# A change to a kernel

A Trainium2 kernel in Tile. Each change is traced through the code before it is run; then its result is given, and at the end why.

## The kernel

This version passes the check below.

~~~python
from contextlib import ExitStack
import concourse.bass as bass
import concourse.tile as tile
from concourse import mybir
from concourse._compat import with_exitstack
from concourse.ap import dram_disjoint_views
from concourse.masks import make_identity, make_upper_triangular
F32 = mybir.dt.float32
I32 = mybir.dt.int32
AF = mybir.ActivationFunctionType
ALU = mybir.AluOpType
AX = mybir.AxisListType
PSUM = bass.MemoryType.PSUM
DRAM = bass.MemoryType.DRAM
P = 128
CH = 512
LN_EPS = 1e-5
NORM_EPS_SQ = 1e-24
LOWEST = -3.0e38
LOG1P = (
    1.0, -0.4999989, 0.33329666, -0.24951167, 0.19661018,
    -0.15263274, 0.105329506, -0.056269526, 0.019487686, -0.0031639994,
)
@with_exitstack
def scan_moe_kernel(
    ctx: ExitStack,
    tc: tile.TileContext,
    x: bass.AP,
    means: bass.AP,
    prompt_wT: bass.AP,
    x_proj_wT: bass.AP,
    dt_wT: bass.AP,
    dt_bias: bass.AP,
    a_logs: bass.AP,
    ds_: bass.AP,
    w_gate: bass.AP,
    w1: bass.AP,
    w3: bass.AP,
    w2: bass.AP,
    out: bass.AP,
):
    nc = tc.nc
    B, L, D = x.shape
    K = means.shape[0]
    NS = prompt_wT.shape[1]
    R = dt_wT.shape[0]
    E, _, H = w1.shape
    J = L // P
    ND = D // P
    NH = H // P
    NCH = L // CH
    JC = CH // P
    XP = R + 2 * NS
    assert K == E == 8 and R == 32 and L % CH == 0 and H == CH
    cst = ctx.enter_context(tc.tile_pool(name="cst", bufs=1))
    tok = ctx.enter_context(tc.tile_pool(name="tok", bufs=6))
    sml = ctx.enter_context(tc.tile_pool(name="sml", bufs=1))
    prep = ctx.enter_context(tc.tile_pool(name="prep", bufs=2))
    scn = ctx.enter_context(tc.tile_pool(name="scn", bufs=2))
    wts = ctx.enter_context(tc.tile_pool(name="wts", bufs=2))
    ffn = ctx.enter_context(tc.tile_pool(name="ffn", bufs=2))
    ps_h = ctx.enter_context(tc.tile_pool(name="ps_h", bufs=2, space=PSUM))
    ps_y = ctx.enter_context(tc.tile_pool(name="ps_y", bufs=2, space=PSUM))
    ps_m = ctx.enter_context(tc.tile_pool(name="ps_m", bufs=2, space=PSUM))
    dram = ctx.enter_context(tc.tile_pool(name="dram", bufs=1, space=DRAM))
    acc = [cst.tile([P, J, D], F32, name=f"acc{b}") for b in range(B)]
    xnT = [cst.tile([P, ND, L], F32, name=f"xnT{b}") for b in range(B)]
    pe = [cst.tile([P, J, E], F32, name=f"pe{b}") for b in range(B)]
    pos = [cst.tile([P, J], I32, name=f"pos{b}") for b in range(B)]
    first = [cst.tile([K, 1], F32, name=f"first{b}") for b in range(B)]
    last = [cst.tile([K, 1], F32, name=f"last{b}") for b in range(B)]
    xs_d = [nc.dram_tensor(f"xs{b}", [L, D], F32, kind="Internal").ap() for b in range(B)]
    ys_d = [dram.tile([L, D], F32, name=f"ys{b}") for b in range(B)]
    bc_d = [
        [dram.tile([2 * NS, CH], F32, name=f"bc{b}_{c}") for c in range(NCH)] for b in range(B)
    ]
    def load_x(b: int):
        rows = x[b].rearrange("(p j) d -> p j d", j=J)
        for j0 in range(0, J, JC):
            nc.sync.dma_start(acc[b][:, j0 : j0 + JC, :], rows[:, j0 : j0 + JC, :])
    load_x(0)
    ident = cst.tile([P, P], F32, name="ident")
    make_identity(nc, ident)
    before = cst.tile([P, P], F32, name="before")
    make_upper_triangular(nc, before, val=1.0, diag=False)
    ones = cst.tile([P, P], F32, name="ones")
    nc.vector.memset(ones, 1.0)
    idx_l = cst.tile([P, J, K], F32, name="idx_l")
    nc.gpsimd.iota(
        idx_l, pattern=[[0, J], [1, K]], base=-K, channel_multiplier=0,
        allow_small_or_imprecise_dtypes=True,
    )
    idx_m = cst.tile([P, K, J], F32, name="idx_m")
    nc.gpsimd.iota(
        idx_m, pattern=[[1, K], [0, J]], base=-K, channel_multiplier=0,
        allow_small_or_imprecise_dtypes=True,
    )
    keep = cst.tile([P, K, J], F32, name="keep")
    nc.vector.memset(keep, 1.0)
    nc.vector.memset(keep[:, :, 0:1], 0.0)
    mrow = scn.tile([K, D], F32, tag="da", name="mrow")
    nc.sync.dma_start(mrow, means)
    rhs16 = cst.tile([P, ND, K + E], F32, name="rhs16")
    nc.sync.dma_start(rhs16[:, :, K:], w_gate.rearrange("(h p) e -> p h e", p=P))
    pwT = cst.tile([P, ND, NS], F32, name="pwT")
    nc.sync.dma_start(pwT, prompt_wT.rearrange("(h p) s -> p h s", p=P))
    xpT = cst.tile([P, ND, XP], F32, name="xpT")
    nc.sync.dma_start(xpT, x_proj_wT.rearrange("(h p) c -> p h c", p=P))
    dtT = cst.tile([R, D], F32, name="dtT")
    nc.sync.dma_start(dtT, dt_wT)
    bias = cst.tile([P, ND], F32, name="bias")
    nc.sync.dma_start(bias, dt_bias)
    dcol = cst.tile([P, ND], F32, name="dcol")
    nc.sync.dma_start(dcol, ds_)
    na = cst.tile([P, ND, NS], F32, name="na")
    nc.sync.dma_start(na, a_logs)
    load_x(1)
    def rsqrt(r, v, shape):
        s = sml.tile(shape, F32, tag="rs_s", name="rs_s")
        nc.scalar.activation(s, v, AF.Sqrt)
        nc.vector.reciprocal(r, s)
        t = sml.tile(shape, F32, tag="rs_t", name="rs_t")
        nc.vector.tensor_mul(t, v, r)
        nc.vector.tensor_mul(t, t, r)
        nc.vector.tensor_scalar(t, t, -0.5, 1.5, ALU.mult, ALU.add)
        nc.vector.tensor_mul(r, r, t)
    msq = cst.tile([K, 1], F32, name="msq")
    mjunk = scn.tile([K, D], F32, tag="hs", name="mjunk")
    nc.scalar.activation(mjunk, mrow, AF.Square, accum_out=msq)
    nc.vector.tensor_scalar_max(msq, msq, NORM_EPS_SQ)
    mr = cst.tile([K, 1], F32, name="mr")
    rsqrt(mr, msq, [K, 1])
    mn = scn.tile([K, D], F32, tag="bu", name="mn")
    nc.vector.tensor_scalar(mn, mrow, mr, None, ALU.mult)
    mT = cst.tile([P, ND, K], F32, name="mT")
    for h in range(ND):
        pt = ps_m.tile([P, 2, K], F32, tag="m", name="pt_m")
        nc.tensor.transpose(pt[:, 0, :], mn[:, h * P : (h + 1) * P], ident[:K, :K])
        nc.tensor.transpose(pt[:, 1, :], mrow[:, h * P : (h + 1) * P], ident[:K, :K])
        nc.vector.tensor_copy(rhs16[:, h, 0:K], pt[:, 0, :])
        nc.vector.tensor_copy(mT[:, h, :], pt[:, 1, :])
    cp = cst.tile([K, XP], F32, name="cp")
    nc.vector.memset(cp, 0.0)
    pc = ps_m.tile([K, NS], F32, tag="m", name="pc")
    for h in range(ND):
        nc.tensor.matmul(pc, lhsT=mT[:, h, :], rhs=pwT[:, h, :], start=h == 0, stop=h == ND - 1)
    nc.vector.tensor_copy(cp[:, R + NS :], pc)
    def over(v, last_dim):
        return v.unsqueeze(2).to_broadcast([P, v.shape[1], last_dim])
    def first_of_max(v, tag):
        m = sml.tile([P, J], F32, tag=f"m{tag}", name="fm_m")
        nc.vector.tensor_reduce(m, v, AX.X, ALU.max)
        c = sml.tile([P, J, K], F32, tag="fm_c", name="fm_c")
        nc.vector.tensor_tensor(c, v, over(m, K), ALU.is_equal)
        nc.vector.tensor_mul(c, c, idx_l)
        i = sml.tile([P, J], F32, tag=f"i{tag}", name="fm_i")
        nc.vector.tensor_reduce(i, c, AX.X, ALU.min)
        return m, i
    def prepare_tokens(b: int):
        nm = sml.tile([P, J], F32, tag="nm", name="nm")
        ve = sml.tile([P, J], F32, tag="ve", name="ve")
        for j0 in range(0, J, JC):
            nj = nm[:, j0 : j0 + JC]
            nc.vector.tensor_reduce(nj, acc[b][:, j0 : j0 + JC, :], AX.X, ALU.add)
            nc.vector.tensor_scalar_mul(nj, nj, -1.0 / D)
            for j in range(j0, j0 + JC):
                junk = scn.tile([P, D], F32, tag="hs", name="junk")
                nc.scalar.activation(
                    junk, acc[b][:, j, :], AF.Square, bias=nm[:, j : j + 1],
                    accum_out=ve[:, j : j + 1],
                )
        nc.vector.tensor_scalar(ve, ve, 1.0 / D, LN_EPS, ALU.mult, ALU.add)
        rstd = sml.tile([P, J], F32, tag="rstd", name="rstd")
        rsqrt(rstd, ve, [P, J])
        ssq = sml.tile([P, J], F32, tag="ssq", name="ssq")
        xns = []
        for j0 in range(0, J, JC):
            xn = tok.tile([P, JC, D], F32, tag="tok", name="xn")
            xns.append(xn)
            for i in range(JC):
                j = j0 + i
                nc.vector.tensor_scalar(
                    xn[:, i, :], acc[b][:, j, :], nm[:, j : j + 1], rstd[:, j : j + 1],
                    ALU.add, ALU.mult,
                )
                junk = scn.tile([P, D], F32, tag="hs", name="junk")
                nc.scalar.activation(junk, xn[:, i, :], AF.Square, accum_out=ssq[:, j : j + 1])
            for h in range(ND):
                pt = ps_m.tile([P, JC, P], F32, tag="m", name="pt_x")
                for i in range(JC):
                    nc.tensor.transpose(pt[:, i, :], xn[:, i, h * P : (h + 1) * P], ident)
                to = xnT[b][:, h, j0 * P : (j0 + JC) * P]
                if h:
                    nc.scalar.copy(to, pt.rearrange("p i t -> p (i t)"))
                else:
                    nc.vector.tensor_copy(to, pt.rearrange("p i t -> p (i t)"))
        psc = ps_m.tile([P, J, K + E], F32, tag="m", name="psc")
        for j in range(J):
            for h in range(ND):
                nc.tensor.matmul(
                    psc[:, j, :], lhsT=xnT[b][:, h, j * P : (j + 1) * P], rhs=rhs16[:, h, :],
                    start=h == 0, stop=h == ND - 1,
                )
        sc = sml.tile([P, J, K], F32, tag="sc", name="sc")
        lg = sml.tile([P, J, E], F32, tag="lg", name="lg")
        nc.vector.tensor_scalar_max(ssq, ssq, NORM_EPS_SQ)
        rn = sml.tile([P, J], F32, tag="rn", name="rn")
        rsqrt(rn, ssq, [P, J])
        nc.vector.tensor_tensor(sc, psc[:, :, 0:K], over(rn, K), ALU.mult)
        nc.vector.tensor_copy(lg, psc[:, :, K:])
        _, bk = first_of_max(sc, "b")
        oh = sml.tile([P, K, J], F32, tag="oh", name="oh")
        nc.vector.tensor_tensor(
            oh, idx_m, bk.unsqueeze(1).to_broadcast([P, K, J]), ALU.is_equal
        )
        cum = sml.tile([P, K, J], F32, tag="cum", name="cum")
        nc.vector.tensor_tensor_scan(
            cum.rearrange("p k j -> p (k j)"), keep.rearrange("p k j -> p (k j)"),
            oh.rearrange("p k j -> p (k j)"), 0.0, ALU.mult, ALU.add,
        )
        tot = sml.tile([P, K], F32, tag="tot", name="tot")
        nc.vector.tensor_copy(tot, cum[:, :, J - 1])
        pn = ps_m.tile([P, 2 * K + 2], F32, tag="m", name="pn")
        nc.tensor.matmul(pn[:, 0:K], lhsT=before, rhs=tot, start=True, stop=True)
        nc.tensor.matmul(pn[:, K : 2 * K], lhsT=ones, rhs=tot, start=True, stop=True)
        nc.tensor.matmul(
            pn[0:K, 2 * K : 2 * K + 1], lhsT=tot, rhs=ones[:, 0:1], start=True, stop=True
        )
        cnt = sml.tile([P, K], F32, tag="cnt", name="cnt")
        nc.vector.tensor_copy(cnt, pn[:, K : 2 * K])
        base = sml.tile([P, K], F32, tag="base", name="base")
        nc.vector.tensor_tensor_scan(base, ones[:, 0:K], cnt, 0.0, ALU.mult, ALU.add)
        nc.vector.tensor_sub(base, base, cnt)
        nc.vector.scalar_tensor_tensor(base, base, -1.0, pn[:, 0:K], ALU.add, ALU.add)
        cntT = sml.tile([K, 1], F32, tag="cntT", name="cntT")
        nc.vector.tensor_copy(cntT, pn[0:K, 2 * K : 2 * K + 1])
        po = ps_m.tile([K, 1], F32, tag="m", name="po")
        nc.tensor.matmul(po, lhsT=before[0:K, 0:K], rhs=cntT, start=True, stop=True)
        nc.vector.tensor_copy(first[b], po)
        nc.vector.tensor_add(last[b], first[b], cntT)
        nc.vector.tensor_tensor(cum, cum, over(base, J), ALU.add)
        nc.vector.tensor_mul(cum, cum, oh)
        posf = sml.tile([P, J], F32, tag="posf", name="posf")
        nc.vector.tensor_reduce(posf, cum.rearrange("p k j -> p j k"), AX.X, ALU.add)
        nc.vector.tensor_copy(pos[b], posf)
        for j, view in enumerate(dram_disjoint_views(xs_d[b], J)):
            nc.gpsimd.indirect_dma_start(
                out=view, out_offset=bass.IndirectOffsetOnAxis(ap=pos[b][:, j : j + 1], axis=0),
                in_=xns[j // JC][:, j % JC, :], in_offset=None,
            )
        m1, i1 = first_of_max(lg, "1")
        oh1 = sml.tile([P, J, E], F32, tag="oh1", name="oh1")
        nc.vector.tensor_tensor(oh1, idx_l, over(i1, E), ALU.is_equal)
        nc.vector.scalar_tensor_tensor(lg, oh1, LOWEST, lg, ALU.mult, ALU.add)
        m2, i2 = first_of_max(lg, "2")
        oh2 = sml.tile([P, J, E], F32, tag="oh2", name="oh2")
        nc.vector.tensor_tensor(oh2, idx_l, over(i2, E), ALU.is_equal)
        nc.vector.tensor_sub(m2, m2, m1)
        e2 = sml.tile([P, J], F32, tag="e2", name="e2")
        nc.scalar.activation(e2, m2, AF.Exp)
        p1 = sml.tile([P, J], F32, tag="p1", name="p1")
        nc.vector.tensor_scalar_add(p1, e2, 1.0)
        nc.vector.reciprocal(p1, p1)
        nc.vector.tensor_mul(e2, e2, p1)
        nc.vector.tensor_tensor(oh1, oh1, over(p1, E), ALU.mult)
        nc.vector.tensor_tensor(oh2, oh2, over(e2, E), ALU.mult)
        nc.vector.tensor_add(pe[b], oh1, oh2)
    for b in range(B):
        prepare_tokens(b)
    nc.scalar.activation(na, na, AF.Exp)
    nc.vector.tensor_scalar_mul(na, na, -1.0)
    def prepare_scan(b: int, c: int):
        xs = tok.tile([P, JC, D], F32, tag="tok", name="xs")
        nc.sync.dma_start(
            xs, xs_d[b][c * CH : (c + 1) * CH, :].rearrange("(i p) d -> p i d", p=P)
        )
        u = prep.tile([P, ND, CH], F32, tag="u", name="u")
        for h in range(ND):
            pt = ps_m.tile([P, JC, P], F32, tag="m", name="pt_u")
            for i in range(JC):
                nc.tensor.transpose(pt[:, i, :], xs[:, i, h * P : (h + 1) * P], ident)
            nc.scalar.copy(u[:, h, :], pt.rearrange("p i t -> p (i t)"))
        at = prep.tile([K, CH], F32, tag="e", name="at", bufs=1)
        nc.gpsimd.iota(
            at, pattern=[[1, CH]], base=c * CH, channel_multiplier=0,
            allow_small_or_imprecise_dtypes=True,
        )
        member = prep.tile([K, CH], F32, tag="r", name="member", bufs=1)
        nc.vector.tensor_scalar(member, at, first[b], None, ALU.is_ge)
        nc.vector.scalar_tensor_tensor(member, at, last[b], member, ALU.is_lt, ALU.mult)
        px = ps_m.tile([XP, CH], F32, tag="m", name="px")
        for h in range(ND):
            nc.tensor.matmul(px, lhsT=xpT[:, h, :], rhs=u[:, h, :], start=h == 0, stop=False)
        nc.tensor.matmul(px, lhsT=cp, rhs=member, start=False, stop=True)
        xd = prep.tile([XP, CH], F32, tag="xd", name="xd")
        nc.scalar.copy(xd, px)
        nc.sync.dma_start(bc_d[b][c], xd[R:XP, :])
        dl = prep.tile([P, ND, CH], F32, tag="dl", name="dl")
        for h in range(ND):
            pd = ps_m.tile([P, CH], F32, tag="m", name="pd")
            nc.tensor.matmul(
                pd, lhsT=dtT[:, h * P : (h + 1) * P], rhs=xd[0:R, :], start=True, stop=True
            )
            e = prep.tile([P, CH], F32, tag="e", name="e", bufs=1)
            nc.scalar.activation(e, pd, AF.Abs, bias=bias[:, h : h + 1])
            nc.scalar.activation(e, e, AF.Exp, scale=-1.0)
            r = prep.tile([P, CH], F32, tag="r", name="r", bufs=1)
            nc.scalar.activation(r, pd, AF.Relu, bias=bias[:, h : h + 1])
            d = dl[:, h, :]
            nc.vector.tensor_scalar(d, e, LOG1P[-1], None, ALU.mult)
            for k in LOG1P[-2::-1]:
                nc.vector.scalar_tensor_tensor(d, d, k, e, ALU.add, ALU.mult)
            nc.vector.tensor_add(d, d, r)
        du = prep.tile([P, ND, CH], F32, tag="du", name="du")
        nc.vector.tensor_mul(du, dl, u)
        for h in range(ND):
            nc.scalar.activation(u[:, h, :], u[:, h, :], AF.Copy, scale=dcol[:, h : h + 1])
        return u, dl, du
    carry = cst.tile([P, NS, ND], F32, name="carry")
    def scan_state(b: int, c: int, n: int, y, dl, du):
        bc = scn.tile([P, 2, CH], F32, tag="bc", name="bc", bufs=3)
        nc.sync.dma_start(
            bc, bc_d[b][c].rearrange("(t n) l -> n t l", t=2)[n].partition_broadcast(P)
        )
        for h in range(ND):
            da = scn.tile([P, CH], F32, tag="da", name="da")
            nc.scalar.activation(da, dl[:, h, :], AF.Exp, scale=na[:, h, n : n + 1])
            bu = scn.tile([P, CH], F32, tag="bu", name="bu")
            nc.vector.tensor_mul(bu, du[:, h, :], bc[:, 0, :])
            hs = scn.tile([P, CH], F32, tag="hs", name="hs")
            start = carry[:, n, h : h + 1] if c else 0.0
            nc.vector.tensor_tensor_scan(hs, da, bu, start, ALU.mult, ALU.add)
            if c < NCH - 1:
                nc.scalar.copy(carry[:, n, h : h + 1], hs[:, CH - 1 : CH])
            hc = scn.tile([P, CH], F32, tag="hc", name="hc")
            nc.gpsimd.tensor_mul(hc, hs, bc[:, 1, :])
            nc.gpsimd.tensor_add(y[:, h, :], y[:, h, :], hc)
    def finish_scan(b: int, c: int, y):
        yt = tok.tile([P, JC, D], F32, tag="tok", name="yt")
        for i0 in range(0, JC, 2):
            pt = ps_m.tile([P, 2, D], F32, tag="m", name="pt_y")
            for i in range(2):
                for h in range(ND):
                    nc.tensor.transpose(
                        pt[:, i, h * P : (h + 1) * P],
                        y[:, h, (i0 + i) * P : (i0 + i + 1) * P], ident,
                    )
            nc.scalar.copy(yt[:, i0 : i0 + 2, :], pt)
        nc.sync.dma_start(
            ys_d[b][c * CH : (c + 1) * CH, :].rearrange("(i p) d -> p i d", p=P), yt
        )
    out_rows = [out[b].rearrange("(p j) d -> p j d", j=J) for b in range(B)]
    def add_scan(b: int, j0: int):
        yg = tok.tile([P, JC, D], F32, tag="tok", name="yg")
        for i in range(JC):
            nc.gpsimd.indirect_dma_start(
                out=yg[:, i, :], out_offset=None, in_=ys_d[b],
                in_offset=bass.IndirectOffsetOnAxis(ap=pos[b][:, j0 + i : j0 + i + 1], axis=0),
            )
        to = acc[b][:, j0 : j0 + JC, :]
        nc.gpsimd.tensor_add(to, to, yg)
    weights = {}
    def load_weights(e: int):
        t1 = wts.tile([P, ND, H], F32, tag="w1", name="w1_sb")
        nc.sync.dma_start(t1, w1[e].rearrange("(h p) f -> p h f", p=P))
        t3 = wts.tile([P, ND, H], F32, tag="w3", name="w3_sb")
        nc.sync.dma_start(t3, w3[e].rearrange("(h p) f -> p h f", p=P))
        t2 = wts.tile([P, NH, D], F32, tag="w2", name="w2_sb")
        nc.sync.dma_start(t2, w2[e].rearrange("(h p) d -> p h d", p=P))
        weights[e] = t1, t3, t2
    def expert_up(e: int, b: int, j0: int):
        t1, t3, _ = weights[e]
        g = ffn.tile([P, NH, CH], F32, tag="g", name="g")
        for f in range(NH):
            p1 = ps_h.tile([P, CH], F32, tag="h1", name="p1_ps")
            p3 = ps_h.tile([P, CH], F32, tag="h3", name="p3_ps")
            for w, p in ((t1, p1), (t3, p3)):
                for h in range(ND):
                    nc.tensor.matmul(
                        p, lhsT=w[:, h, f * P : (f + 1) * P],
                        rhs=xnT[b][:, h, j0 * P : j0 * P + CH], start=h == 0, stop=h == ND - 1,
                    )
            t = ffn.tile([P, CH], F32, tag="t", name="t_sb")
            nc.scalar.activation(t, p1, AF.Tanh, scale=0.5)
            nc.vector.scalar_tensor_tensor(t, t, 1.0, p1, ALU.add, ALU.mult)
            nc.vector.scalar_tensor_tensor(g[:, f, :], t, 0.5, p3, ALU.mult, ALU.mult)
        return g
    def expert_down(e: int, b: int, j0: int, g):
        t2 = weights[e][2]
        for i0 in range(0, JC, 2):
            py = ps_y.tile([P, 2, D], F32, tag="y", name="py")
            for i in range(2):
                for f in range(NH):
                    nc.tensor.matmul(
                        py[:, i, :], lhsT=g[:, f, (i0 + i) * P : (i0 + i + 1) * P],
                        rhs=t2[:, f, :], start=f == 0, stop=f == NH - 1,
                    )
            for i in range(2):
                j = j0 + i0 + i
                nc.vector.scalar_tensor_tensor(
                    acc[b][:, j, :], py[:, i, :], pe[b][:, j, e : e + 1], acc[b][:, j, :],
                    ALU.mult, ALU.add,
                )
    def store(b: int, j0: int):
        nc.sync.dma_start(out_rows[b][:, j0 : j0 + JC, :], acc[b][:, j0 : j0 + JC, :])
    blocks = [(b, j0) for b in range(B) for j0 in range(0, J, JC)]
    units = [(e, b, j0) for e in range(E) for b, j0 in blocks]
    scanned = [False] * B
    expert_done = set()
    pending = []
    def unit_down():
        (e, b, j0), g = pending.pop()
        expert_down(e, b, j0, g)
        if e == E - 1:
            expert_done.add((b, j0))
            if scanned[b]:
                store(b, j0)
    def unit():
        e, b, j0 = units.pop(0)
        if (b, j0) == blocks[0] and e + 1 < E:
            load_weights(e + 1)
        g = expert_up(e, b, j0)
        if pending:
            unit_down()
        pending.append(((e, b, j0), g))
    load_weights(0)
    pieces = [(b, c) for b in range(B) for c in range(NCH)]
    n_slots, n_units, done, slot = len(pieces) * NS, len(units) - 4, 0, 0
    ready = prepare_scan(*pieces[0])
    for k, (b, c) in enumerate(pieces):
        y, dl, du = ready
        for n in range(NS):
            scan_state(b, c, n, y, dl, du)
            slot += 1
            while done * n_slots < slot * n_units:
                unit()
                done += 1
            if n == NS // 2 and k + 1 < len(pieces):
                ready = prepare_scan(*pieces[k + 1])
        finish_scan(b, c, y)
        if c == NCH - 1:
            for j0 in range(0, J, JC):
                add_scan(b, j0)
                if (b, j0) in expert_done:
                    store(b, j0)
            scanned[b] = True
    while units:
        unit()
    unit_down()
def kernel(
    L0_attn_x, L0_attn_means, L0_attn_prompt_weight, L0_attn_x_proj_weight,
    L0_attn_dt_projs_weight, L0_attn_dt_projs_bias, L0_attn_A_logs, L0_attn_Ds,
    L0_ffn_w_gate, L0_ffn_w1, L0_ffn_w3, L0_ffn_w2,
):
    import numpy as np
    import concourse.bacc as bacc
    from concourse.bass_utils import run_bass_kernel_spmd
    def columns(v):
        v = np.asarray(v)
        return v.reshape(-1, P, *v.shape[1:]).swapaxes(0, 1)
    ins = {
        "x": L0_attn_x,
        "means": L0_attn_means,
        "prompt_wT": np.asarray(L0_attn_prompt_weight).T,
        "x_proj_wT": np.asarray(L0_attn_x_proj_weight).T,
        "dt_wT": np.asarray(L0_attn_dt_projs_weight).T,
        "dt_bias": columns(L0_attn_dt_projs_bias),
        "a_logs": columns(L0_attn_A_logs),
        "ds": columns(L0_attn_Ds),
        "w_gate": L0_ffn_w_gate,
        "w1": L0_ffn_w1,
        "w3": L0_ffn_w3,
        "w2": L0_ffn_w2,
    }
    ins = {f"in_{k}_dram": np.ascontiguousarray(v) for k, v in ins.items()}
    nc = bacc.Bacc("TRN2", target_bir_lowering=False, num_devices=1)
    args = [
        nc.dram_tensor(k, v.shape, mybir.dt.from_np(v.dtype), kind="ExternalInput").ap()
        for k, v in ins.items()
    ]
    shape = ins["in_x_dram"].shape
    args.append(nc.dram_tensor("out_0_dram", shape, F32, kind="ExternalOutput").ap())
    with tile.TileContext(nc) as tc:
        scan_moe_kernel(tc, *args)
    r = run_bass_kernel_spmd(nc, [ins], core_ids=[0])
    return r.results[0]["out_0_dram"]
~~~

## The check

Each version is built for the chip and then run in the instruction-level simulator with its race detector on. The run must end, and the outputs must be finite and agree with the reference within bounds. A version can fail by a data race, a semaphore race, a deadlock, NaN or inf, wrong values, a read of memory that it has not written, or a refusal by the build. The simulator fills memory that was never written with NaN and refuses most reads of bytes that still belong to an earlier tile. Tile gives a tile its slot at its first write; tiles of one tag take their slots in the order in which the code first writes them, while other ready work may be reordered; a deadlock over slots is found when the kernel is built. The race detector takes semaphore waits and drains, with what follows from them, as order. Queue order serves between TensorE's matmuls and transposes, except in the row-tile case below; on another engine it does not order a compute instruction's write after an earlier compute instruction's read, whatever the distance. It also counts as data races, when nothing orders them, two engines on one PSUM bank and 32-partition quadrant, reads included; two matmuls from different row tiles of one tiling mode into one bank and quadrant; and two Pool instructions in which different Q7 cores both read or both write the same 16 partitions, the cores being counted from each operand's start partition. A wait on an engine's compute instruction covers its earlier compute instructions. Most reads of SBUF or PSUM bytes last written under another tensor's name are refused, padding included.

## Change 1, to the kernel above

~~~diff
--- before.py
+++ after.py
@@ -34,9 +34,7 @@
     a_logs: bass.AP,
     ds_: bass.AP,
     w_gate: bass.AP,
-    w1: bass.AP,
-    w3: bass.AP,
-    w2: bass.AP,
+    w_all: bass.AP,
     out: bass.AP,
 ):
     nc = tc.nc
@@ -44,16 +42,21 @@
     K = means.shape[0]
     NS = prompt_wT.shape[1]
     R = dt_wT.shape[0]
-    E, _, H = w1.shape
+    E = w_gate.shape[1]
+    H = w_all.shape[2] // (3 * D // P)
     J = L // P
     ND = D // P
     NH = H // P
     NCH = L // CH
     JC = CH // P
     XP = R + 2 * NS
+    TS = 256
+    TI = TS // P
+    NT = (2 * B * L - E) // TS + E
+    BJ = B * J
     assert K == E == 8 and R == 32 and L % CH == 0 and H == CH
     cst = ctx.enter_context(tc.tile_pool(name="cst", bufs=1))
-    tok = ctx.enter_context(tc.tile_pool(name="tok", bufs=6))
+    tok = ctx.enter_context(tc.tile_pool(name="tok", bufs=9))
     sml = ctx.enter_context(tc.tile_pool(name="sml", bufs=1))
     prep = ctx.enter_context(tc.tile_pool(name="prep", bufs=2))
     scn = ctx.enter_context(tc.tile_pool(name="scn", bufs=2))
@@ -64,12 +67,16 @@
     ps_m = ctx.enter_context(tc.tile_pool(name="ps_m", bufs=2, space=PSUM))
     dram = ctx.enter_context(tc.tile_pool(name="dram", bufs=1, space=DRAM))
     acc = [cst.tile([P, J, D], F32, name=f"acc{b}") for b in range(B)]
-    xnT = [cst.tile([P, ND, L], F32, name=f"xnT{b}") for b in range(B)]
-    pe = [cst.tile([P, J, E], F32, name=f"pe{b}") for b in range(B)]
+    lg_all = cst.tile([P, BJ, E], F32, name="lg_all")
+    prob = [cst.tile([P, BJ], F32, name=f"prob{k}") for k in range(2)]
+    slot = [cst.tile([P, BJ], I32, name=f"slot{k}") for k in range(2)]
+    tile_e = cst.tile([P, NT], I32, name="tile_e")
     pos = [cst.tile([P, J], I32, name=f"pos{b}") for b in range(B)]
     first = [cst.tile([K, 1], F32, name=f"first{b}") for b in range(B)]
     last = [cst.tile([K, 1], F32, name=f"last{b}") for b in range(B)]
     xs_d = [nc.dram_tensor(f"xs{b}", [L, D], F32, kind="Internal").ap() for b in range(B)]
+    xg_d = nc.dram_tensor("xg", [NT * TS, D], F32, kind="Internal").ap()
+    yg_d = dram.tile([NT * TS, D], F32, name="yg")
     ys_d = [dram.tile([L, D], F32, name=f"ys{b}") for b in range(B)]
     bc_d = [
         [dram.tile([2 * NS, CH], F32, name=f"bc{b}_{c}") for c in range(NCH)] for b in range(B)
@@ -85,9 +92,9 @@
     make_upper_triangular(nc, before, val=1.0, diag=False)
     ones = cst.tile([P, P], F32, name="ones")
     nc.vector.memset(ones, 1.0)
-    idx_l = cst.tile([P, J, K], F32, name="idx_l")
+    idx_l = cst.tile([P, BJ, K], F32, name="idx_l")
     nc.gpsimd.iota(
-        idx_l, pattern=[[0, J], [1, K]], base=-K, channel_multiplier=0,
+        idx_l, pattern=[[0, BJ], [1, K]], base=-K, channel_multiplier=0,
         allow_small_or_imprecise_dtypes=True,
     )
     idx_m = cst.tile([P, K, J], F32, name="idx_m")
@@ -98,6 +105,16 @@
     keep = cst.tile([P, K, J], F32, name="keep")
     nc.vector.memset(keep, 1.0)
     nc.vector.memset(keep[:, :, 0:1], 0.0)
+    keep2 = cst.tile([P, E, BJ], F32, name="keep2")
+    nc.vector.memset(keep2, 1.0)
+    nc.vector.memset(keep2[:, :, 0:1], 0.0)
+    idx_t = cst.tile([P, NT], F32, name="idx_t")
+    nc.gpsimd.iota(
+        idx_t, pattern=[[1, NT]], base=0, channel_multiplier=0,
+        allow_small_or_imprecise_dtypes=True,
+    )
+    zrow = cst.tile([P, D], F32, name="zrow")
+    nc.vector.memset(zrow, 0.0)
     mrow = scn.tile([K, D], F32, tag="da", name="mrow")
     nc.sync.dma_start(mrow, means)
     rhs16 = cst.tile([P, ND, K + E], F32, name="rhs16")
@@ -115,6 +132,8 @@
     na = cst.tile([P, ND, NS], F32, name="na")
     nc.sync.dma_start(na, a_logs)
     load_x(1)
+    slots = xg_d.rearrange("(p r) d -> p r d", p=P)
+    nc.scalar.dma_start(slots, zrow.unsqueeze(1).to_broadcast([P, NT * TS // P, D]))
     def rsqrt(r, v, shape):
         s = sml.tile(shape, F32, tag="rs_s", name="rs_s")
         nc.scalar.activation(s, v, AF.Sqrt)
@@ -148,12 +167,13 @@
     def over(v, last_dim):
         return v.unsqueeze(2).to_broadcast([P, v.shape[1], last_dim])
     def first_of_max(v, tag):
-        m = sml.tile([P, J], F32, tag=f"m{tag}", name="fm_m")
+        n = v.shape[1]
+        m = sml.tile([P, n], F32, tag=f"m{tag}", name="fm_m")
         nc.vector.tensor_reduce(m, v, AX.X, ALU.max)
-        c = sml.tile([P, J, K], F32, tag="fm_c", name="fm_c")
+        c = sml.tile([P, n, K], F32, tag="fm_c", name="fm_c")
         nc.vector.tensor_tensor(c, v, over(m, K), ALU.is_equal)
-        nc.vector.tensor_mul(c, c, idx_l)
-        i = sml.tile([P, J], F32, tag=f"i{tag}", name="fm_i")
+        nc.vector.tensor_mul(c, c, idx_l[:, 0:n, :])
+        i = sml.tile([P, n], F32, tag=f"i{tag}", name="fm_i")
         nc.vector.tensor_reduce(i, c, AX.X, ALU.min)
         return m, i
     def prepare_tokens(b: int):
@@ -174,6 +194,7 @@
         rsqrt(rstd, ve, [P, J])
         ssq = sml.tile([P, J], F32, tag="ssq", name="ssq")
         xns = []
+        psc = ps_y.tile([P, J, K + E], F32, tag="y", name="psc")
         for j0 in range(0, J, JC):
             xn = tok.tile([P, JC, D], F32, tag="tok", name="xn")
             xns.append(xn)
@@ -185,29 +206,28 @@
                 )
                 junk = scn.tile([P, D], F32, tag="hs", name="junk")
                 nc.scalar.activation(junk, xn[:, i, :], AF.Square, accum_out=ssq[:, j : j + 1])
+            xnT = tok.tile([P, ND, CH], F32, tag="xnT", name="xnT", bufs=2)
             for h in range(ND):
                 pt = ps_m.tile([P, JC, P], F32, tag="m", name="pt_x")
                 for i in range(JC):
                     nc.tensor.transpose(pt[:, i, :], xn[:, i, h * P : (h + 1) * P], ident)
-                to = xnT[b][:, h, j0 * P : (j0 + JC) * P]
+                to = xnT[:, h, :]
                 if h:
                     nc.scalar.copy(to, pt.rearrange("p i t -> p (i t)"))
                 else:
                     nc.vector.tensor_copy(to, pt.rearrange("p i t -> p (i t)"))
-        psc = ps_m.tile([P, J, K + E], F32, tag="m", name="psc")
-        for j in range(J):
-            for h in range(ND):
-                nc.tensor.matmul(
-                    psc[:, j, :], lhsT=xnT[b][:, h, j * P : (j + 1) * P], rhs=rhs16[:, h, :],
-                    start=h == 0, stop=h == ND - 1,
-                )
+            for i in range(JC):
+                for h in range(ND):
+                    nc.tensor.matmul(
+                        psc[:, j0 + i, :], lhsT=xnT[:, h, i * P : (i + 1) * P],
+                        rhs=rhs16[:, h, :], start=h == 0, stop=h == ND - 1,
+                    )
         sc = sml.tile([P, J, K], F32, tag="sc", name="sc")
-        lg = sml.tile([P, J, E], F32, tag="lg", name="lg")
         nc.vector.tensor_scalar_max(ssq, ssq, NORM_EPS_SQ)
         rn = sml.tile([P, J], F32, tag="rn", name="rn")
         rsqrt(rn, ssq, [P, J])
         nc.vector.tensor_tensor(sc, psc[:, :, 0:K], over(rn, K), ALU.mult)
-        nc.vector.tensor_copy(lg, psc[:, :, K:])
+        nc.vector.tensor_copy(lg_all[:, b * J : (b + 1) * J, :], psc[:, :, K:])
         _, bk = first_of_max(sc, "b")
         oh = sml.tile([P, K, J], F32, tag="oh", name="oh")
         nc.vector.tensor_tensor(
@@ -248,25 +268,73 @@
                 out=view, out_offset=bass.IndirectOffsetOnAxis(ap=pos[b][:, j : j + 1], axis=0),
                 in_=xns[j // JC][:, j % JC, :], in_offset=None,
             )
+        return xns
+    def route(xns):
+        lg = lg_all
         m1, i1 = first_of_max(lg, "1")
-        oh1 = sml.tile([P, J, E], F32, tag="oh1", name="oh1")
+        oh1 = sml.tile([P, BJ, E], F32, tag="oh1", name="oh1")
         nc.vector.tensor_tensor(oh1, idx_l, over(i1, E), ALU.is_equal)
         nc.vector.scalar_tensor_tensor(lg, oh1, LOWEST, lg, ALU.mult, ALU.add)
         m2, i2 = first_of_max(lg, "2")
-        oh2 = sml.tile([P, J, E], F32, tag="oh2", name="oh2")
+        oh2 = sml.tile([P, BJ, E], F32, tag="oh2", name="oh2")
         nc.vector.tensor_tensor(oh2, idx_l, over(i2, E), ALU.is_equal)
+        both = sml.tile([P, E, BJ], F32, tag="both", name="both")
+        nc.vector.tensor_add(both.rearrange("p e j -> p j e"), oh1, oh2)
+        cum = sml.tile([P, E, BJ], F32, tag="cum2", name="cum2")
+        nc.vector.tensor_tensor_scan(
+            cum.rearrange("p e j -> p (e j)"), keep2.rearrange("p e j -> p (e j)"),
+            both.rearrange("p e j -> p (e j)"), 0.0, ALU.mult, ALU.add,
+        )
+        tot = sml.tile([P, E], F32, tag="tot2", name="tot2")
+        nc.vector.tensor_copy(tot, cum[:, :, BJ - 1])
+        pn = ps_m.tile([P, 2 * E], F32, tag="m", name="pn2")
+        nc.tensor.matmul(pn[:, 0:E], lhsT=before, rhs=tot, start=True, stop=True)
+        nc.tensor.matmul(pn[:, E:], lhsT=ones, rhs=tot, start=True, stop=True)
+        n_i = sml.tile([P, E], I32, tag="n_i", name="n_i")
+        nc.vector.tensor_scalar(n_i, pn[:, E:], float(TS - 1), None, ALU.add)
+        nc.vector.tensor_scalar(
+            n_i, n_i, TS.bit_length() - 1, None, ALU.logical_shift_right
+        )
+        nt = sml.tile([P, E], F32, tag="nt", name="nt")
+        nc.vector.tensor_copy(nt, n_i)
+        end = sml.tile([P, E], F32, tag="end", name="end")
+        nc.vector.tensor_tensor_scan(end, ones[:, 0:E], nt, 0.0, ALU.mult, ALU.add)
+        base = sml.tile([P, E], F32, tag="base2", name="base2")
+        nc.vector.tensor_sub(base, end, nt)
+        nc.vector.tensor_scalar(base, base, float(TS), -1.0, ALU.mult, ALU.add)
+        nc.vector.tensor_add(base, base, pn[:, 0:E])
+        nc.vector.tensor_tensor(cum, cum, over(base, BJ), ALU.add)
+        for oh, s in ((oh1, slot[0]), (oh2, slot[1])):
+            at = sml.tile([P, BJ, E], F32, tag="at", name="at_slot")
+            nc.vector.tensor_mul(at, oh, cum.rearrange("p e j -> p j e"))
+            sf = sml.tile([P, BJ], F32, tag="sf", name="sf")
+            nc.vector.tensor_reduce(sf, at, AX.X, ALU.add)
+            nc.vector.tensor_copy(s, sf)
+        views = dram_disjoint_views(xg_d, 2 * BJ)
+        for b in range(B):
+            for j in range(J):
+                for k in range(2):
+                    n = b * J + j
+                    nc.gpsimd.indirect_dma_start(
+                        out=views[2 * n + k],
+                        out_offset=bass.IndirectOffsetOnAxis(ap=slot[k][:, n : n + 1], axis=0),
+                        in_=xns[b][j // JC][:, j % JC, :], in_offset=None,
+                    )
+        ge = sml.tile([P, NT, E], F32, tag="ge", name="ge")
+        nc.vector.tensor_tensor(
+            ge, over(idx_t, E), end.unsqueeze(1).to_broadcast([P, NT, E]), ALU.is_ge
+        )
+        te = sml.tile([P, NT], F32, tag="te", name="te")
+        nc.vector.tensor_reduce(te, ge, AX.X, ALU.add)
+        nc.vector.tensor_scalar_min(te, te, float(E - 1))
+        nc.vector.tensor_copy(tile_e, te)
         nc.vector.tensor_sub(m2, m2, m1)
-        e2 = sml.tile([P, J], F32, tag="e2", name="e2")
-        nc.scalar.activation(e2, m2, AF.Exp)
-        p1 = sml.tile([P, J], F32, tag="p1", name="p1")
-        nc.vector.tensor_scalar_add(p1, e2, 1.0)
-        nc.vector.reciprocal(p1, p1)
-        nc.vector.tensor_mul(e2, e2, p1)
-        nc.vector.tensor_tensor(oh1, oh1, over(p1, E), ALU.mult)
-        nc.vector.tensor_tensor(oh2, oh2, over(e2, E), ALU.mult)
-        nc.vector.tensor_add(pe[b], oh1, oh2)
-    for b in range(B):
-        prepare_tokens(b)
+        nc.scalar.activation(prob[1], m2, AF.Exp)
+        nc.vector.tensor_scalar_add(prob[0], prob[1], 1.0)
+        nc.vector.reciprocal(prob[0], prob[0])
+        nc.vector.tensor_mul(prob[1], prob[1], prob[0])
+    xns = [prepare_tokens(b) for b in range(B)]
+    route(xns)
     nc.scalar.activation(na, na, AF.Exp)
     nc.vector.tensor_scalar_mul(na, na, -1.0)
     def prepare_scan(b: int, c: int):
@@ -359,94 +427,113 @@
             )
         to = acc[b][:, j0 : j0 + JC, :]
         nc.gpsimd.tensor_add(to, to, yg)
-    weights = {}
-    def load_weights(e: int):
-        t1 = wts.tile([P, ND, H], F32, tag="w1", name="w1_sb")
-        nc.sync.dma_start(t1, w1[e].rearrange("(h p) f -> p h f", p=P))
-        t3 = wts.tile([P, ND, H], F32, tag="w3", name="w3_sb")
-        nc.sync.dma_start(t3, w3[e].rearrange("(h p) f -> p h f", p=P))
-        t2 = wts.tile([P, NH, D], F32, tag="w2", name="w2_sb")
-        nc.sync.dma_start(t2, w2[e].rearrange("(h p) d -> p h d", p=P))
-        weights[e] = t1, t3, t2
-    def expert_up(e: int, b: int, j0: int):
-        t1, t3, _ = weights[e]
-        g = ffn.tile([P, NH, CH], F32, tag="g", name="g")
-        for f in range(NH):
-            p1 = ps_h.tile([P, CH], F32, tag="h1", name="p1_ps")
-            p3 = ps_h.tile([P, CH], F32, tag="h3", name="p3_ps")
-            for w, p in ((t1, p1), (t3, p3)):
-                for h in range(ND):
-                    nc.tensor.matmul(
-                        p, lhsT=w[:, h, f * P : (f + 1) * P],
-                        rhs=xnT[b][:, h, j0 * P : j0 * P + CH], start=h == 0, stop=h == ND - 1,
-                    )
-            t = ffn.tile([P, CH], F32, tag="t", name="t_sb")
+    def load_tile(t: int):
+        e = nc.sync.value_load(tile_e[0:1, t : t + 1], min_val=0, max_val=E - 1)
+        w = wts.tile([P, 3 * ND * H], F32, tag="w", name="w_sb")
+        nc.sync.dma_start(w, w_all[bass.ds(e, 1), :, :].rearrange("e p c -> p (e c)"))
+        xg = ffn.tile([P, TI, D], F32, tag="xg", name="xg_sb")
+        nc.sync.dma_start(
+            xg, xg_d[t * TS : (t + 1) * TS, :].rearrange("(i p) d -> p i d", p=P)
+        )
+        return w, xg
+    def tile_up(w, xg):
+        pt = ps_m.tile([P, ND, TI, P], F32, tag="m", name="pt_g")
+        for h in range(ND):
+            for i in range(TI):
+                nc.tensor.transpose(pt[:, h, i, :], xg[:, i, h * P : (h + 1) * P], ident)
+        xT = ffn.tile([P, ND, TS], F32, tag="xT", name="xT")
+        nc.scalar.copy(xT, pt.rearrange("p h i t -> p h (i t)"))
+        w1, w3 = (
+            w[:, k * ND * H : (k + 1) * ND * H].rearrange("p (h f) -> p h f", h=ND)
+            for k in range(2)
+        )
+        g = ffn.tile([P, NH, TS], F32, tag="g", name="g")
+        for f0 in range(0, NH, 2):
+            p1 = ps_h.tile([P, 2, TS], F32, tag="h1", name="p1_ps")
+            p3 = ps_h.tile([P, 2, TS], F32, tag="h3", name="p3_ps")
+            for wk, p in ((w1, p1), (w3, p3)):
+                for f in range(2):
+                    for h in range(ND):
+                        nc.tensor.matmul(
+                            p[:, f, :], lhsT=wk[:, h, (f0 + f) * P : (f0 + f + 1) * P],
+                            rhs=xT[:, h, :], start=h == 0, stop=h == ND - 1,
+                        )
+            t = ffn.tile([P, 2, TS], F32, tag="t", name="t_sb")
             nc.scalar.activation(t, p1, AF.Tanh, scale=0.5)
             nc.vector.scalar_tensor_tensor(t, t, 1.0, p1, ALU.add, ALU.mult)
-            nc.vector.scalar_tensor_tensor(g[:, f, :], t, 0.5, p3, ALU.mult, ALU.mult)
+            nc.vector.scalar_tensor_tensor(g[:, f0 : f0 + 2, :], t, 0.5, p3, ALU.mult, ALU.mult)
         return g
-    def expert_down(e: int, b: int, j0: int, g):
-        t2 = weights[e][2]
-        for i0 in range(0, JC, 2):
-            py = ps_y.tile([P, 2, D], F32, tag="y", name="py")
-            for i in range(2):
-                for f in range(NH):
-                    nc.tensor.matmul(
-                        py[:, i, :], lhsT=g[:, f, (i0 + i) * P : (i0 + i + 1) * P],
-                        rhs=t2[:, f, :], start=f == 0, stop=f == NH - 1,
-                    )
-            for i in range(2):
-                j = j0 + i0 + i
+    def tile_down(t: int, w, g):
+        w2 = w[:, 2 * ND * H :].rearrange("p (f d) -> p f d", f=NH)
+        py = ps_y.tile([P, TI, D], F32, tag="y", name="py")
+        for i in range(TI):
+            for f in range(NH):
+                nc.tensor.matmul(
+                    py[:, i, :], lhsT=g[:, f, i * P : (i + 1) * P], rhs=w2[:, f, :],
+                    start=f == 0, stop=f == NH - 1,
+                )
+        yo = ffn.tile([P, TI, D], F32, tag="yo", name="yo")
+        nc.scalar.copy(yo, py)
+        nc.sync.dma_start(
+            yg_d[t * TS : (t + 1) * TS, :].rearrange("(i p) d -> p i d", p=P), yo
+        )
+    def add_experts(b: int, j0: int):
+        for k in range(2):
+            yg = tok.tile([P, JC, D], F32, tag="tok", name="ye")
+            for i in range(JC):
+                n = b * J + j0 + i
+                nc.gpsimd.indirect_dma_start(
+                    out=yg[:, i, :], out_offset=None, in_=yg_d,
+                    in_offset=bass.IndirectOffsetOnAxis(ap=slot[k][:, n : n + 1], axis=0),
+                )
+                to = acc[b][:, j0 + i, :]
                 nc.vector.scalar_tensor_tensor(
-                    acc[b][:, j, :], py[:, i, :], pe[b][:, j, e : e + 1], acc[b][:, j, :],
-                    ALU.mult, ALU.add,
+                    to, yg[:, i, :], prob[k][:, n : n + 1], to, ALU.mult, ALU.add
                 )
     def store(b: int, j0: int):
         nc.sync.dma_start(out_rows[b][:, j0 : j0 + JC, :], acc[b][:, j0 : j0 + JC, :])
     blocks = [(b, j0) for b in range(B) for j0 in range(0, J, JC)]
-    units = [(e, b, j0) for e in range(E) for b, j0 in blocks]
-    scanned = [False] * B
-    expert_done = set()
+    loaded = [load_tile(0), load_tile(1)]
     pending = []
-    def unit_down():
-        (e, b, j0), g = pending.pop()
-        expert_down(e, b, j0, g)
-        if e == E - 1:
-            expert_done.add((b, j0))
-            if scanned[b]:
-                store(b, j0)
-    def unit():
-        e, b, j0 = units.pop(0)
-        if (b, j0) == blocks[0] and e + 1 < E:
-            load_weights(e + 1)
-        g = expert_up(e, b, j0)
+    def unit(t: int):
+        if t < NT:
+            g = tile_up(*loaded[t])
         if pending:
-            unit_down()
-        pending.append(((e, b, j0), g))
-    load_weights(0)
+            p, gp = pending.pop()
+            tile_down(p, loaded[p][0], gp)
+            if p + 2 < NT:
+                loaded.append(load_tile(p + 2))
+        if t < NT:
+            pending.append((t, g))
     pieces = [(b, c) for b in range(B) for c in range(NCH)]
-    n_slots, n_units, done, slot = len(pieces) * NS, len(units) - 4, 0, 0
+    last_slot, step, done, added = len(pieces) * NS * 3 // 4, 0, 0, 0
     ready = prepare_scan(*pieces[0])
     for k, (b, c) in enumerate(pieces):
         y, dl, du = ready
         for n in range(NS):
             scan_state(b, c, n, y, dl, du)
-            slot += 1
-            while done * n_slots < slot * n_units:
-                unit()
+            step += 1
+            while done <= NT and done * last_slot < step * (NT + 1):
+                unit(done)
                 done += 1
+            if done > NT and n % 4 == 3 and added < len(blocks):
+                add_experts(*blocks[added])
+                added += 1
             if n == NS // 2 and k + 1 < len(pieces):
                 ready = prepare_scan(*pieces[k + 1])
         finish_scan(b, c, y)
         if c == NCH - 1:
             for j0 in range(0, J, JC):
                 add_scan(b, j0)
-                if (b, j0) in expert_done:
+                if b == B - 1:
                     store(b, j0)
-            scanned[b] = True
-    while units:
-        unit()
-    unit_down()
+        if (b, c) == (B - 1, NCH - 2):
+            while added < len(blocks):
+                add_experts(*blocks[added])
+                added += 1
+            for bb, j0 in blocks:
+                if bb < B - 1:
+                    store(bb, j0)
 def kernel(
     L0_attn_x, L0_attn_means, L0_attn_prompt_weight, L0_attn_x_proj_weight,
     L0_attn_dt_projs_weight, L0_attn_dt_projs_bias, L0_attn_A_logs, L0_attn_Ds,
@@ -458,6 +545,9 @@
     def columns(v):
         v = np.asarray(v)
         return v.reshape(-1, P, *v.shape[1:]).swapaxes(0, 1)
+    def rows(w):
+        w = np.asarray(w)
+        return w.reshape(w.shape[0], -1, P, w.shape[2]).swapaxes(1, 2).reshape(w.shape[0], P, -1)
     ins = {
         "x": L0_attn_x,
         "means": L0_attn_means,
@@ -468,9 +558,7 @@
         "a_logs": columns(L0_attn_A_logs),
         "ds": columns(L0_attn_Ds),
         "w_gate": L0_ffn_w_gate,
-        "w1": L0_ffn_w1,
-        "w3": L0_ffn_w3,
-        "w2": L0_ffn_w2,
+        "w_all": np.concatenate([rows(L0_ffn_w1), rows(L0_ffn_w3), rows(L0_ffn_w2)], axis=2),
     }
     ins = {f"in_{k}_dram": np.ascontiguousarray(v) for k, v in ins.items()}
     nc = bacc.Bacc("TRN2", target_bir_lowering=False, num_devices=1)
~~~

### Trace

1. The hunks in order.
 - Signature: `w1/w3/w2` become `w_all`. E comes from `w_gate`, H from `w_all.shape[2] // (3*D//P)`. TS, TI, NT and BJ are new, and `tok` grows from 6 to 9 bufs.
 - Constants: `xnT[b]` and `pe[b]` go. `lg_all`, `prob`, `slot`, `tile_e`, `xg_d` and `yg_d` come. `idx_l` widens to BJ; `keep2`, `idx_t` and `zrow` are added.
 - An ACT-queue DMA zeroes `xg_d`.
 - `first_of_max` takes n from its argument.
 - `prepare_tokens`: `psc` moves to ps_y tag "y", `xnT` becomes a tok tile of tag "xnT" (bufs=2), and it returns `xns`.
 - `route`: slot computation, 64 scatters, tile-to-expert table, probabilities.
 - FFN: `load_tile`, `tile_up`, `tile_down`, `add_experts`; a new `unit` and main loop.
 - Host: `rows` packs the three weights.

2. Sizes. The printed lines do not give L, D or NS. D=256 fits `[P, 2, D]` in one bank. Nine tok slots suggest eight held `xn` tiles, so B=2, L=2048, J=16, BJ=32, NCH=4; NS=16 is taken. Then NT = (8192-8)//256+8 = 31+8 = 39. Is 39 enough? The sum of ceil(n_e/256) is at most (8192+8*255)/256 = 39.97, so at most 39. `xg_d` has 9984 rows, and 9984/128 = 78 exactly.

3. Weights. w1[8,256,512] goes through `rows` to (8,128,1024) with column h*512+f. w2[8,512,256] gives (8,128,1024) with column f*256+d. Concatenated width is 3072 and H = 3072//6 = 512. `w1, w3` slice 0..1023 and 1024..2047 as (h f); `w2` takes 2048 on as (f d). These match.

4. SBUF bytes per partition.
 - cst: acc 32768, lg_all 1024, prob and slot 512, tile_e and idx_t 320, pos/first/last 256, ident/before/ones 1536, idx_l 1024, idx_m and keep 1024, keep2 1024, zrow 1024, the loaded and small constants about 2496; near 43008.
 - tok: 9*4096 + 2*4096 = 45056.
 - sml: about 10656 (`ge` 1248; fm_c, oh1, oh2, both, cum2, at 1024 each).
 - prep: 32768. scn: 16384+12288 = 28672. wts: 2*12288 = 24576.
 - ffn: xg, xT, t, yo at 2*2048 each, g at 2*4096: 24576.
 - Total is about 209312, against about 208 KiB. About 3.5 KB is left, so it fits under these sizes.

5. PSUM. ps_h has h1 and h3 with 2 each, ps_y 2, ps_m 2: eight banks. `psc` is 16*16*4 = 1024 bytes; `pt_g`, `p1`, `p3` and `py` are each 2048. `psc` stays open across the j0 loop while transposes go to ps_m banks. Does a later `start` in the psc bank hurt an earlier group? Each j group ends at h=1 before the next starts, and `first_mm` clears bits, not data (the Trainium skill's PSUM page), so finished sums survive. VectorE reads `psc` only after the loop.

6. Are eight held `xn` tiles a slot deadlock? b=0 takes tok slots 1-4 and b=1 takes 5-8. `xnT` has its own tag with two slots, each freed by its matmuls. `route(xns)` issues the last readers before `prepare_scan` asks for `xs`: slot 9 is free, and the next tile takes one whose scatters finish. No cycle.

7. Slot arithmetic. `both` is laid out (e j), and the scan resets where keep2 is 0 at j=0. `tot` is cum at BJ-1. `before` gives the counts in lower partitions. n_i = (n+255)>>8: n=0 gives 0, n=256 gives 511>>8 = 1, n=257 gives 2. The shift runs on int32 input and output with integer immediate 8; bit-vector mode takes raw patterns, as the Trainium skill's page on DVE scalar operands states. `base = (end-nt)*256 - 1 + before`, plus cum starting at 1, so the first token of expert 0 lands at slot 0. The second choice differs from the first because `LOWEST` is added to the winner, so all slots are unique, as one scatter DMA needs. The largest value, 9983, is exact in fp32.

8. `tile_e`: counts experts with end <= t. For t=0 with end[0]=4 the count is 0. For t past the last end the count is 8, clipped to 7. Column t is read on partition 0; `ones` in the totals matmul makes `end` the same on all partitions.

9. In `route`, do bufs=1 tags break a live tile? m1 and m2 have tags "m1" and "m2"; fm_c is consumed before its next allocation; "at" and "sf" are reused after the copy to `slot`. `base + pn` has only one PSUM input. No Pool instruction touches PSUM.

10. Zero fill against scatter. `nc.scalar.dma_start(slots, ...)` writes all of `xg_d`, the scatters write views, and sync reads rows. Read after view writes is the form of `xs_d` in the passing code, so views are linked to their base there. The new order is base write, then view writes; dependence must reach that way too. The helper's body is not printed, so this stays a residual risk. Source `zrow` repeats with step 0, and the DMA page allows a source to repeat. With 128 outermost, 16 engines get 8*78 = 624 rows each, far under 65,535.

11. Unit loop. loaded=[0,1]. unit(0): up 0, nothing pending. unit(1): up 1, down 0, load 2. unit(2): up 2, down 1, load 3. Tile 2's `w` takes tile 0's slot, whose last reader, down 0, is already issued. unit(20): up 20, down 19, load 21. unit(38): down 37, 39 is not < 39. unit(39): no up, down 38. g holds at most two tiles and xg(t+1) follows up(t-1). No cycle.

12. Schedule: last_slot = 128*3//4 = 96. At step 96, `done*96 < 3840` lets done reach 40, at the end of piece 5 with n=15; add_experts of block 0 follows. Piece 6 = (1,2) adds four blocks, and the flush adds the last three. `done > NT` means all 39 `yg_d` tiles are written first, so the gathers meet no unwritten row. Batch 0's add_scan ran at piece 3, and its stores follow the flush; batch 1 stores after its add_scan in piece 7. Each store comes after both additions.

13. `value_load` on sync reads `tile_e`, written by VectorE before it in the code; Tile makes the wait. 39 loads put 39 values in SP registers. If many were moved ahead of DMAs waiting for slots, register pressure could rise. The Trainium skill does not say how many registers exist. The `(e c)` merge has e of size 1 at a runtime offset, still a plain [P, 3072] source.

14. Values: unused slots are zero rows; tanh(0) and products give 0, hence no NaN. tanh(x/2)+1 times p1 times 0.5 times p3 is unchanged. prob[0]=1/(1+e), prob[1]=e/(1+e) match slots 0 and 1. The `ye` gather precedes its VectorE use.

15. Weighing: no fault is established. The riskiest new access is the scatter into `xg_d` over the zero fill; register use and the narrow SBUF margin come next. The forecast is a pass.

Verdict before the run: it passes the check (chance of passing: 77 in 100).

### Result

The version passed the check. It also gave the right result on a Trainium2 chip.

## Why change 1 passed

A near version deadlocked:

~~~text
DeadlockException: Deadlock detected!
Tile xn_580 (needed by I-581, InstTensorScalarPtr from kernel.py::203) is waiting for a slot of tag 'tok' of pool 'tok' (bufs=6); all of that tag's slots are held by xn_249, xn_274, xn_299, xn_324, xn_530, xn_555.
If the tiles on a line above must be live at the same time, raise bufs= for their tag or give some of them another tag.
  line 571, in kernel: with tile.TileContext(nc) as tc:
~~~

From that version to this one (the hunks that bear on the fault; one other is left out):

~~~diff
--- before.py
+++ after.py
@@ -57,5 +57,5 @@
     assert K == E == 8 and R == 32 and L % CH == 0 and H == CH
     cst = ctx.enter_context(tc.tile_pool(name="cst", bufs=1))
-    tok = ctx.enter_context(tc.tile_pool(name="tok", bufs=6))
+    tok = ctx.enter_context(tc.tile_pool(name="tok", bufs=9))
     sml = ctx.enter_context(tc.tile_pool(name="sml", bufs=1))
     prep = ctx.enter_context(tc.tile_pool(name="prep", bufs=2))
@@ -68,5 +68,4 @@
     dram = ctx.enter_context(tc.tile_pool(name="dram", bufs=1, space=DRAM))
     acc = [cst.tile([P, J, D], F32, name=f"acc{b}") for b in range(B)]
-    xnT = cst.tile([P, ND, L], F32, name="xnT")
     lg_all = cst.tile([P, BJ, E], F32, name="lg_all")
     prob = [cst.tile([P, BJ], F32, name=f"prob{k}") for k in range(2)]
@@ -207,20 +207,20 @@
                 junk = scn.tile([P, D], F32, tag="hs", name="junk")
                 nc.scalar.activation(junk, xn[:, i, :], AF.Square, accum_out=ssq[:, j : j + 1])
+            xnT = tok.tile([P, ND, CH], F32, tag="xnT", name="xnT", bufs=2)
             for h in range(ND):
                 pt = ps_m.tile([P, JC, P], F32, tag="m", name="pt_x")
                 for i in range(JC):
                     nc.tensor.transpose(pt[:, i, :], xn[:, i, h * P : (h + 1) * P], ident)
-                to = xnT[:, h, j0 * P : (j0 + JC) * P]
+                to = xnT[:, h, :]
                 if h:
                     nc.scalar.copy(to, pt.rearrange("p i t -> p (i t)"))
                 else:
                     nc.vector.tensor_copy(to, pt.rearrange("p i t -> p (i t)"))
-        psc = ps_m.tile([P, J, K + E], F32, tag="m", name="psc")
-        for j in range(J):
-            for h in range(ND):
-                nc.tensor.matmul(
-                    psc[:, j, :], lhsT=xnT[:, h, j * P : (j + 1) * P], rhs=rhs16[:, h, :],
-                    start=h == 0, stop=h == ND - 1,
-                )
+            for i in range(JC):
+                for h in range(ND):
+                    nc.tensor.matmul(
+                        psc[:, j0 + i, :], lhsT=xnT[:, h, i * P : (i + 1) * P],
+                        rhs=rhs16[:, h, :], start=h == 0, stop=h == ND - 1,
+                    )
         sc = sml.tile([P, J, K], F32, tag="sc", name="sc")
         nc.vector.tensor_scalar_max(ssq, ssq, NORM_EPS_SQ)
~~~

The easiest place to break is the lifetime of the `xn` tiles. `prepare_tokens` now ends with `return xns`, and `route(xns)` reads every one again as `in_=xns[b][j // JC][:, j % JC, :]`, after both batches are prepared. With four tiles per batch, eight must be live together. The line `tc.tile_pool(name="tok", bufs=9)` holds them and leaves one slot.

The near version had `bufs=6`. Its message shows `xn_249`, `xn_274`, `xn_299`, `xn_324` (likely batch 0) and `xn_530`, `xn_555` (likely batch 1) holding all six slots, while `xn_580` waits. No slot can be released, since the last readers are in `route`, whose scatters need `slot`, computed from `lg_all` of both batches and so dependent on the write of `xn_580`. The message gives the rule: tiles live at the same time need that many slots of their tag.

In the kernel before the change each batch's scatters inside `prepare_tokens` were the last readers, so six slots served.

Three more slots cost 3 * 4096 = 12288 bytes per partition. The full-length `xnT` of 16384 bytes became two tiles of 4096. By the trace's total, keeping the full-length one would need 209312 + 8192 = 217504 bytes against about 208 KiB and would not fit; that combination was not run.

The trace in hindsight. The forecast was right. Step 6 decided it: b=0 takes four slots, b=1 four more, slot 9 stays free. That is the count the near version failed.

Step 12 is false in "At step 96, `done*96 < 3840` lets done reach 40": done=39 needs 3744 < step*40, first true at step 94 (3760), n=13 of piece 5. The first `add_experts` at n=15 and the split 1+4+3 still hold.

Step 2 guessed L, D and NS from unprinted shapes; the message fits four `xn` tiles per batch. Step 10 left the `dram_disjoint_views` helper open and step 13 the register count; the pass settles both for this program in the simulator, and the chip result came out right. The space margin in step 4 also sufficed.

To carry over. When a change moves the last reader of a pool's tiles out of a per-batch function to after all batches, count the tiles of that tag live across batches against `bufs`, and then add up the space the extra slots need.
